# A change to a kernel

A Trainium2 kernel in Tile. Each change is traced through the code before it is run; then its result is given, and at the end why.

## The inputs

From the reference program:

~~~python
kernel_name = 'mk_gnn_ffn_d4_gnn_r32_0f6aa9'
~~~

The reference program's inputs, by name, type and shape:

~~~text
x: float32 [3125, 256]
src: int32 [53125]
dst: int32 [53125]
edge_attr_64: float32 [53125, 64]
edge_type_8: int32 [53125]
L0_gnn_g0: float32 [256]
L0_gnn_b0: float32 [256]
L0_gnn_W1a: float32 [256, 256]
L0_gnn_b1a: float32 [256]
L0_gnn_g1: float32 [256]
L0_gnn_bt1: float32 [256]
L0_gnn_W1b: float32 [256, 256]
L0_gnn_b1b: float32 [256]
L0_gnn_W2a: float32 [256, 256]
L0_gnn_b2a: float32 [256]
L0_gnn_g2: float32 [256]
L0_gnn_bt2: float32 [256]
L0_gnn_W2b: float32 [256, 256]
L0_gnn_b2b: float32 [256]
L0_ffn_W_fx: float32 [256, 512]
L0_ffn_b_fx: float32 [512]
L0_ffn_W_x: float32 [256, 512]
L0_ffn_b_x: float32 [512]
L0_ffn_W_slice: float32 [64, 64]
L0_ffn_b_slice: float32 [64]
L0_ffn_W_q: float32 [64, 64]
L0_ffn_W_k: float32 [64, 64]
L0_ffn_W_v: float32 [64, 64]
L0_ffn_W_out: float32 [512, 256]
L0_ffn_b_out: float32 [256]
L0_ffn_temperature: float32 [1, 8, 1, 1]
L1_gnn_W: float32 [256, 256]
L1_gnn_att_src: float32 [4, 64]
L1_gnn_att_dst: float32 [4, 64]
L1_gnn_bias: float32 [256]
L1_gnn_lin_w: float32 [256, 256]
L1_gnn_lin_b: float32 [256]
L1_ffn_Wr: float32 [256, 8]
L1_ffn_br: float32 [8]
L1_ffn_ln_g: float32 [8, 256]
L1_ffn_ln_b: float32 [8, 256]
L1_ffn_W1: float32 [8, 256, 1024]
L1_ffn_b1: float32 [8, 1024]
L1_ffn_W2: float32 [8, 1024, 256]
L1_ffn_b2: float32 [8, 256]
L2_gnn_W1: float32 [256, 576]
L2_gnn_b1: float32 [256]
L2_gnn_W2: float32 [256, 256]
L2_gnn_b2: float32 [256]
L2_gnn_W_ih: float32 [768, 256]
L2_gnn_b_ih: float32 [768]
L2_gnn_W_hh: float32 [768, 256]
L2_gnn_b_hh: float32 [768]
L2_ffn_router_w: float32 [32, 256]
L2_ffn_router_b: float32 [32]
L2_ffn_W1: float32 [32, 256, 64]
L2_ffn_b1: float32 [32, 64]
L2_ffn_W2: float32 [32, 64, 256]
L2_ffn_b2: float32 [32, 256]
L3_gnn_basis: float32 [4, 256, 256]
L3_gnn_w_comp: float32 [8, 4]
L3_gnn_bias: float32 [256]
L3_ffn_router_w1: float32 [256, 128]
L3_ffn_router_b1: float32 [128]
L3_ffn_router_w2: float32 [128, 6]
L3_ffn_router_b2: float32 [6]
L3_ffn_expert_w1: float32 [6, 256, 256]
L3_ffn_expert_b1: float32 [6, 256]
L3_ffn_expert_w2: float32 [6, 256, 256]
L3_ffn_expert_b2: float32 [6, 256]
L3_ffn_expert_w3: float32 [6, 256, 256]
L3_ffn_expert_b3: float32 [6, 256]
~~~

## The kernel

This version passes the check below. Parts that the changes do not touch are left out, as marked.

~~~python
from contextlib import ExitStack
import concourse.bass as bass
import concourse.tile as tile
from concourse import mybir
from concourse.masks import make_identity
from concourse._compat import with_exitstack
F32 = mybir.dt.float32
F32R = mybir.dt.float32r
BF16 = mybir.dt.bfloat16
I32 = mybir.dt.int32
U32 = mybir.dt.uint32
AF = mybir.ActivationFunctionType
# ... lines 13 to 19 left out
P = 128
NT = 25
NP = NT * P
# ... lines 23 to 36 left out
def graph_kernel(ctx: ExitStack, tc: tile.TileContext, a: dict, out: bass.AP):
# ... lines 38 to 94 left out
    before = const.tile([P, P], F32, name="before", tag="before")
# ... lines 96 to 249 left out
    RE = 68
# ... lines 251 to 255 left out
    etab = table("edges", NS_ * P, RE)
# ... lines 257 to 266 left out
    def empty_slots(z, j0, j1):
        for j in range(j0, j1):
            i = nc.sync.dma_start(etab[j * SL * P:(j + 1) * SL * P, :].rearrange("(p b r) w -> p b (r w)", p=P, b=2),
                                  z[:, None, :].to_broadcast([P, 2, SL // 2 * RE]))
# ... lines 271 to 422 left out
    def record(pool, h):
        rec = pool.tile([P, EH, RE], F32, name="rec", tag="rec")
        c, t = h // 2, h % 2 * EH
        nc.sync.dma_start(rec[:, :, 4:RE], a["attr_run"].rearrange("(c p t) f -> c p t f", c=EC, p=P)[c, :, t:t + EH])
# ... lines 427 to 503 left out
            ns = slice(t * P, (t + n) * P)
            for m in range(KC):
                nc.scalar.activation(xT[:, m, ns], xT[:, m, ns], AF.Identity, bias=sc[:, m, 1:2], scale=sc[:, m, 0:1])
            hs = halves(work, [P, KC, 512], "h0")
            split(hs[0][:, :, :n * P], hs[1][:, :, :n * P], xT[:, :, ns])
            node_product(psum, u, t, n, hs, w1)
    def node_product(psum, u, t, n, hs, w):
        for j in range(n):
            js = slice(j * P, (j + 1) * P)
            po = psum.tile([P, D], F32, name="po", tag="po")
            chained(po, three([lambda c, h=h: h[:, c, js] for h in hs], [lambda c, w_=w_: w_[:, c, :] for w_ in w]))
            split(u[0][:, t + j, :], u[1][:, t + j, :], po)
    def one_hots(work, e, n):
        o = work.tile([P, 2, n, P], BF16, name="oab", tag=f"oab{n}", bufs=3)
        nc.vector.tensor_tensor(o, lane_b[:, None, None, :].to_broadcast([P, 2, n, P]),
                                e.rearrange("p n k -> p k n").unsqueeze(3).to_broadcast([P, 2, n, P]), ALU.is_equal)
        return o
    def count_block(work, psum, g, i, A):
        t, n = GRP[g]
        pa = psum.tile([P, 512], F32, name="pa", tag="pa")
        v = ends.rearrange("p (j i) k -> p j i k", i=SL)
        o = one_hots(work, v[:, t:t + n, i, 0:2], n)
        for j in range(n):
            pairs = [(o[:, 0, j, :], o[:, 1, j, :])]
            if i == t + j:
                r = one_hots(work, v[:, t + j, NT:SL, 0:2], 1)
                pairs += [(ident_b, ident_b), (r[:, 0, 0, :], r[:, 1, 0, :])]
            chained(pa[:, j * P:(j + 1) * P], pairs)
        nc.scalar.copy(A, pa[:, :n * P])
    def aggregate(psum, g, u, block, zT, bias, st):
        t, n = GRP[g]
        pz = [psum.tile([P, 512], F32, name=f"pz{m}", tag=f"pz{m}") for m in range(KC)]
        for i in range(NT):
            A = block(i)
            for m in range(KC):
                for k in range(2):
                    nc.tensor.matmul(pz[m][:, :n * P], lhsT=u[k][:, i, m * P:(m + 1) * P], rhs=A,
                                     start=(i == 0 and k == 0), stop=(i == NT - 1 and k == 1))
        for m in range(KC):
            nc.scalar.activation(zT[:, m, t * P:(t + n) * P], pz[m][:, :n * P], AF.Identity, bias=bias[:, m:m + 1])
            node_stats(st, m, g, zT)
    def gin_hidden(pool, work, zT, st, gam, bet):
        sc = pool.tile([P, KC, 2], F32, name="zc", tag="zc")
        for m in range(KC):
            nc.vector.tensor_copy(sc[:, m, :], batch_scale(st[:, m], gam[:, m:m + 1], bet[:, m:m + 1]))
        def group(t, n):
            ns = slice(t * P, (t + n) * P)
            for m in range(KC):
                nc.scalar.activation(zT[:, m, ns], zT[:, m, ns], AF.Relu, bias=sc[:, m, 1:2], scale=sc[:, m, 0:1])
            hs = halves(work, [P, KC, 512], "hz")
            split(hs[0][:, :, :n * P], hs[1][:, :, :n * P], zT[:, :, ns])
            return hs
        return group
    def gin_fast(s2, rpool):
        with tc.tile_pool(name="ginz", bufs=1) as zpool:
            zT = zpool.tile([P, KC, NP], F32, name="zT", tag="zT")
            st = zpool.tile([P, KC, 7, 6], F32, name="zst", tag="zst")
            u = halves(zpool, [P, NT, D], "u")
            five = {}
            with tc.tile_pool(name="gk", bufs=1) as keep:
                with tc.tile_pool(name="ends0", bufs=1) as pool:
                    state, *more = edge_ends(keep, pool)
                with tc.tile_pool(name="sortp", bufs=2, space=PSUM) as psum, tc.tile_pool(name="gi", bufs=1) as pool, \
                        tc.tile_pool(name="gsw", bufs=1) as swork, \
                        tc.tile_pool(name="giw", bufs=1) as iwork:
                    v = gin_vectors(zpool)
                    w1 = split_weight(pool, pool, a["L0_gnn_W1a"], "w1a")
                    z = keep.tile([P, SL // 2 * RE], F32, name="z", tag="z")
                    nc.gpsimd.memset(z, -1.0)
                    empty_slots(z, 0, 5)
                    recs = [record(rpool, h) for h in range(2)]
                    empty_slots(z, 5, 8)
                    chunk = sort_edges(swork, psum, state, *more)
                    empty_source = empty_sources(keep.tile([P, QT, RE], F32, name="zs", tag="zs"))
                    for c in range(EC):
                        chunk(c)
                        if c == 0:
                            gin_input(pool, iwork, psum, v, u, w1, zT)
                        for h in (2 * c, 2 * c + 1):
                            if h + 2 < 2 * EC:
# ... lines 584 to 590 stand in the diff
                            if READY[g] == c:
                                load_ends(g)
                    window_starts(swork, psum, state)
                    nc.vector.tensor_reduce(doubt[:, 0:1], state["bad"], AX.X, ALU.max)
                with tc.tile_pool(name="gap", bufs=2, space=PSUM) as psum, tc.tile_pool(name="gw", bufs=2) as work:
                    def counted(g, i):
                        t, n = GRP[g]
                        if i % 5 == 0:
                            five[0] = work.tile([P, 5, 512], F32R, name="A5", tag="A5", bufs=3)
                        A = five[0][:, i % 5, :n * P]
                        count_block(work, psum, g, i, A)
                        if i % 5 == 4:
                            nc.scalar.dma_start(acnt[i - 4:i + 1, :, t * P:(t + n) * P].rearrange("i p d -> p i d"),
                                                five[0][:, :, :n * P].bitcast(F32))
                        return A
                    for g in range(7):
                        aggregate(psum, g, u, lambda i: counted(g, i), zT, v["b1a"], st)
                with tc.tile_pool(name="erp", bufs=2, space=PSUM) as psum, tc.tile_pool(name="erw", bufs=2) as work:
                    end_rows(psum, work)
                    window_targets()
            with tc.tile_pool(name="gm", bufs=1) as pool, tc.tile_pool(name="gmw", bufs=2) as work, \
                    tc.tile_pool(name="gmp", bufs=2, space=PSUM) as psum:
                w1b, w2a = (split_weight(pool, pool, a[f"L0_gnn_W{k}"], f"w{k}") for k in ("1b", "2a"))
                hidden = gin_hidden(pool, work, zT, st, v["g1"], v["bt1"])
                for t, n in GRP:
                    hs = hidden(t, n)
                    h1 = work.tile([P, KC, 512], F32, name="h1", tag="h1")
                    for m in range(KC):
                        ms = slice(m * P, (m + 1) * P)
                        ph = psum.tile([P, 512], F32, name="ph", tag="ph")
                        chained(ph[:, :n * P], three([lambda c, w_=w_: w_[:, c, ms] for w_ in w1b],
                                                     [lambda c, h=h: h[:, c, :n * P] for h in hs]))
                        nc.scalar.activation(h1[:, m, :n * P], ph[:, :n * P], AF.Relu, bias=v["b1b"][:, m:m + 1])
                    h1s = halves(work, [P, KC, 512], "h1s")
                    split(h1s[0][:, :, :n * P], h1s[1][:, :, :n * P], h1[:, :, :n * P])
                    node_product(psum, u, t, n, h1s, w2a)
            with tc.tile_pool(name="g2w", bufs=2) as work, tc.tile_pool(name="g2p", bufs=2, space=PSUM) as psum, \
                    tc.tile_pool(name="s2w", bufs=1) as swork, tc.tile_pool(name="s2p", bufs=1, space=PSUM) as spsum:
                source_ends(s2, swork)
                chunk = sort_sources(s2, swork, spsum)
                send = send_sources(rpool, s2)
                def stored(g, i):
                    t, n = GRP[g]
                    if i % 5 == 0:
                        five[0] = work.tile([P, 5, 512], F32R, name="A5", tag="A5", bufs=3)
                        nc.sync.dma_start(five[0][:, :, :n * P].bitcast(F32),
                                          acnt[i:i + 5, :, t * P:(t + n) * P].rearrange("i p d -> p i d"))
                    return five[0][:, i % 5, :n * P]
                chunk(0)
                for g in range(7):
                    send()
                    chunk(g + 1)
                    aggregate(psum, g, u, lambda i: stored(g, i), zT, v["b2a"], st)
                send()
            with tc.tile_pool(name="gn", bufs=1) as pool, tc.tile_pool(name="gnw", bufs=2) as work, \
                    tc.tile_pool(name="gnp", bufs=4, space=PSUM) as psum:
                w2b = split_weight(pool, pool, a["L0_gnn_W2b"], "w2b")
                b2b = split_row(pool, pool, a["L0_gnn_b2b"], "b2b")
                hidden = gin_hidden(pool, work, zT, st, v["g2"], v["bt2"])
                for t, n in GRP:
                    hs = hidden(t, n)
                    for j in range(n):
                        js = slice(j * P, (j + 1) * P)
                        po = psum.tile([P, D], F32, name="po", tag="po")
                        chained(po, three([lambda c, h=h: h[:, c, js] for h in hs],
                                          [lambda c, w_=w_: w_[:, c, :] for w_ in w2b]) + [(ones2, b2b)])
                        add_relu(t + j, po)
    NQ, QT = 2 * NT, 10
    qtab = table("by_source", NQ * QT * P, RE)
    def empty_sources(z):
        nc.gpsimd.memset(z, 0.0)
# ... lines 662 to 669 stand in the diff
            nc.sync.dma_start(si[:, k, :].rearrange("p (c t) -> p c t", c=EC),
                              a[f"{s}_run"][0:EP].rearrange("(c p t) -> p c t", c=EC, p=P))
        hi = work.tile([P, ET], I32, name="hi2", tag="hi2")
        nc.vector.tensor_single_scalar(hi, si[:, 0, :], 6, op=ALU.arith_shift_right)
        nc.vector.tensor_copy(s2["half"], hi)
        nc.vector.tensor_single_scalar(hi, si[:, 0, :], 63, op=ALU.bitwise_and)
        nc.vector.tensor_copy(s2["place"], hi)
        nc.vector.tensor_copy(s2["to"], si[:, 1, :])
    def sort_sources(s2, work, psum):
        K = NQ
        total = work.tile([P, K], F32, name="tot2", tag="tot2")
        nc.vector.memset(total, 0.0)
        over = work.tile([P, ECT], F32, name="over2", tag="over2")
        nc.vector.memset(over, 0.0)
        def chunk(c):
            cs = slice(c * ECT, (c + 1) * ECT)
            oh = work.tile([P, ECT, K], BF16, name="oh", tag="oh")
            nc.vector.tensor_tensor(oh, iota[:, None, :K].to_broadcast([P, ECT, K]),
                                    s2["half"][:, cs].unsqueeze(2).to_broadcast([P, ECT, K]), ALU.is_equal)
            run, part = running(work, oh, K)
            cnt = work.tile([P, K], F32, name="cnt2", tag="cnt2")
            nc.vector.tensor_copy(cnt, part[:, 4, :])
            ps = psum.tile([P, 512], F32, name="pfx2", tag="pfx2")
            chained(ps[:, :K], [(upper, cnt), (ones, total)])
            nc.vector.tensor_tensor(total, total, cnt, ALU.add)
            bi = work.tile([P, 2, K], I32, name="bi", tag="bi")
            nc.vector.tensor_copy(bi[:, 0, :], ps[:, :K])
            nc.vector.tensor_single_scalar(bi[:, 1, :], bi[:, 0, :], 4, op=ALU.arith_shift_right)
            nc.vector.tensor_single_scalar(bi[:, 0, :], bi[:, 0, :], 15, op=ALU.bitwise_and)
            bb = work.tile([P, 2, K], BF16, name="bb", tag="bb")
            nc.vector.tensor_copy(bb, bi)
            nc.vector.tensor_tensor(part[:, 0:4, :], part[:, 0:4, :], bb[:, 0:1, :].to_broadcast([P, 4, K]), ALU.add)
            nc.vector.tensor_tensor(run, run, part[:, 0:4, :].unsqueeze(2).to_broadcast([P, 4, ECT // 4, K]), ALU.add)
            nc.vector.tensor_tensor(run, run, oh.rearrange("p (b t) k -> p b t k", b=4), ALU.mult)
            rk = work.tile([P, 2, ECT], F32, name="rk2", tag="rk2")
            nc.vector.tensor_reduce(rk[:, 0, :], run.rearrange("p b t k -> p (b t) k"), AX.X, ALU.add)
            nc.vector.tensor_tensor(oh, oh, bb[:, 1:2, :].to_broadcast([P, ECT, K]), ALU.mult)
            nc.vector.tensor_reduce(rk[:, 1, :], oh, AX.X, ALU.add)
            nc.vector.scalar_tensor_tensor(rk[:, 0, :], rk[:, 1, :], 16.0, rk[:, 0, :], op0=ALU.mult, op1=ALU.add)
            nc.vector.tensor_single_scalar(rk[:, 1, :], rk[:, 0, :], float(QT * P), op=ALU.is_ge)
            nc.vector.tensor_tensor(over, over, rk[:, 1, :], ALU.max)
            nc.vector.scalar_tensor_tensor(rk[:, 0, :], s2["half"][:, cs], float(QT * P), rk[:, 0, :],
                                           op0=ALU.mult, op1=ALU.add)
            nc.vector.scalar_tensor_tensor(rk[:, 0, :], rk[:, 1, :], float(FAR), rk[:, 0, :], op0=ALU.mult, op1=ALU.add)
            nc.vector.tensor_copy(s2["row"][:, cs], rk[:, 0, :])
            if c == EC - 1:
                nc.vector.tensor_reduce(doubt[:, 1:2], over, AX.X, ALU.max)
        return chunk
    def send_sources(pool, s2):
        n = 2 * EC
        recs = [record(pool, h) for h in range(2)]
        done = iter(range(n))
        def send():
            for h in (next(done), next(done)):
                if h + 2 < n:
                    recs.append(record(pool, h + 2))
                hs = slice(h * EH, (h + 1) * EH)
                rec = recs[h]
                nc.gpsimd.memset(rec[:, :, 2:4], 0.0)
                nc.gpsimd.tensor_copy(rec[:, :, 0:1], s2["place"][:, hs].unsqueeze(2))
                nc.gpsimd.tensor_copy(rec[:, :, 1:2].bitcast(I32), s2["to"][:, hs].unsqueeze(2))
                for t in range(EH):
                    apart(put_rows(qtab, s2["row"][:, h * EH + t:h * EH + t + 1], rec[:, t, :], NQ * QT * P), qtab)
        return send
    def msg_fast():
        ptab = dram.tile([2, NP, D], F32, name="msg_p", tag="msg_p")
        qrow = table("msg_q", NP, D)
        rtab = table("msg_r", NP, D + 2)
        with tc.tile_pool(name="msg", bufs=1) as keep:
            hmv = keep.tile([P, NT, 2], F32, name="hmv", tag="hmv")
            xs = halves(keep, [P, KC, NP], "mx")
            with tc.tile_pool(name="msgx", bufs=1) as xp, tc.tile_pool(name="msgw", bufs=2) as work, \
                    tc.tile_pool(name="msgp", bufs=2, space=PSUM) as psum:
                w1 = [split_weight(xp, work, a["L2_gnn_W1T"][k * D:(k + 1) * D, :], f"mw{k}") for k in range(2)]
                b1 = split_row(xp, xp, a["L2_gnn_b1"], "mb1")
                mv = ln_stats(X, NT)
                nc.vector.tensor_copy(hmv, mv)
                for t, n in GRP:
                    xl = work.tile([P, 4, D], F32, name="xl", tag="xl")
                    for j in range(n):
# ... lines 750 to 767 left out
            with tc.tile_pool(name="mw", bufs=1) as wp, tc.tile_pool(name="me", bufs=2) as work, \
# ... lines 769 to 783 left out
                for h in range(NQ):
# ... lines 785 to 787 left out
                    rec = work.tile([P, QT, RE + 64], F32, name="rec", tag="rec", bufs=3)
                    nc.sync.dma_start(rec[:, :, 0:RE], qtab[h * QT * P:(h + 1) * QT * P, :].rearrange("(t p) w -> p t w", p=P))
                    g = work.tile([P, QT, D], F32, name="g", tag="g", bufs=3)
                    for t in range(QT):
                        gather(g[:, t, :], qrow, rec[:, t, 1:2].bitcast(I32))
                    oS = rec[:, :, RE:RE + 64].bitcast(F32R)
                    nc.vector.tensor_tensor(oS, iota[:, None, :].to_broadcast([P, QT, 64]),
                                            rec[:, :, 0:1].to_broadcast([P, QT, 64]), ALU.is_equal)
                    L = work.tile([P, QT, P], F32R, name="L", tag="L")
                    lo = work.tile([64, QT, P], F32R, name="lo", tag="lo")
                    for q in range(0, QT, 4):
                        n = min(4, QT - q)
                        pt = psum.tile([P, 4, P], F32, name="pt", tag="pt")
                        for r in range(n):
                            nc.tensor.transpose(pt[:, r, :], rec[:, q + r, 4:RE + 64], ident)
# ... lines 803 to 805 left out
                    for q in range(0, QT, 2):
# ... lines 807 to 817 left out
                        for r in range(2):
                            nc.tensor.matmul(pa[:, 0:D + 2], lhsT=oS[:, q + r, :], rhs=m[:, r, :],
                                             start=(q + r == 0), stop=False)
                            nc.tensor.matmul(pa[:, 0:D], lhsT=oS[:, q + r, :], rhs=ml[:, r, :],
                                             start=False, stop=(q + r == QT - 1))
# ... lines 823 to 1250 left out
    def slice_attention():
# ... lines 1252 to 1263 left out
        with ExitStack() as st:
# ... lines 1265 to 1268 left out
            with tc.tile_pool(name="slx", bufs=1) as xpool:
                with tc.tile_pool(name="slp", bufs=2, space=PSUM) as psum:
# ... lines 1271 to 1288 left out
                    xT, _ = ln_turned(xpool, work, psum, "slxT")
# ... lines 1290 to 1376 left out
    def gat_general():
# ... lines 1378 to 1392 left out
        with tc.tile_pool(name="gat", bufs=1) as pool, tc.tile_pool(name="gatw", bufs=2) as work, \
# ... lines 1394 to 1400 left out
            xT, _ = ln_turned(pool, work, psum, "gatxT")
# ... lines 1402 to 1493 left out
    def msg_general():
# ... lines 1495 to 1503 left out
        ptab, qtab = table("msg_p", NP, D), table("msg_q", NP, D)
# ... lines 1505 to 1507 left out
        with tc.tile_pool(name="msg", bufs=1) as keep:
            with tc.tile_pool(name="msgw", bufs=2) as work, tc.tile_pool(name="msgp", bufs=2, space=PSUM) as psum:
                xT, mv = ln_turned(keep, work, psum, "msgxT")
                for t, n in GRP:
                    for tab, k0, bias in ((ptab, 0, mb1), (qtab, 2, None)):
# ... lines 1513 to 1525 left out
            def message(pool, psum, t):
# ... lines 1527 to 1532 left out
                gather(gq, qtab, col["dst"][:, t:t + 1])
# ... lines 1534 to 1585 left out
    def rel_general():
# ... lines 1587 to 1604 left out
        with tc.tile_pool(name="rel", bufs=1) as pool, tc.tile_pool(name="relw", bufs=2) as work, \
# ... lines 1606 to 1617 left out
            xT, _ = ln_turned(pool, work, psum, "relxT")
# ... lines 1619 to 1748 left out
    def moe_eight():
        E8, G, MG = 8, 256, 32
        tab, dtab = sorted_table("e8_rows", MG * G), table("e8_out", NP, D)
        with tc.tile_pool(name="moe", bufs=1) as keep:
# ... lines 1753 to 1833 left out
    def moe_thirty_two():
        E32, MG = 32, 56
        tab, dtab = sorted_table("e32_rows", MG * P), table("e32_out", NP, D)
        with tc.tile_pool(name="top1", bufs=1) as keep:
            with tc.tile_pool(name="top1r", bufs=1) as pool, tc.tile_pool(name="top1w", bufs=2) as work, \
# ... lines 1839 to 1857 left out
                _, tf = best(pool, lg, 32)
# ... lines 1859 to 1887 left out
    def moe_six():
        E6, G, MG = 6, 256, 30
        tab, dtab = sorted_table("e6_rows", MG * G), table("e6_out", NP, D)
        with tc.tile_pool(name="top2", bufs=1) as keep:
# ... lines 1892 to 2090 left out
~~~

## The check

Each version is built for the chip and then run in the instruction-level simulator with its race detector on. The run must end, and the outputs must be finite and agree with the reference within bounds. A version can fail by a data race, a semaphore race, a deadlock, NaN or inf, wrong values, a read of memory that it has not written, or a refusal by the build. The simulator fills memory that was never written with NaN and refuses most reads of bytes that still belong to an earlier tile. Tile gives a tile its slot at its first write; tiles of one tag take their slots in the order in which the code first writes them, while other ready work may be reordered; a deadlock over slots is found when the kernel is built. The race detector takes semaphore waits and drains, with what follows from them, as order. Queue order serves between TensorE's matmuls and transposes, except in the row-tile case below; on another engine it does not order a compute instruction's write after an earlier compute instruction's read, whatever the distance. It also counts as data races, when nothing orders them, two engines on one PSUM bank and 32-partition quadrant, reads included; two matmuls from different row tiles of one tiling mode into one bank and quadrant; and two Pool instructions in which different Q7 cores both read or both write the same 16 partitions, the cores being counted from each operand's start partition. A wait on an engine's compute instruction covers its earlier compute instructions. Most reads of SBUF or PSUM bytes last written under another tensor's name are refused, padding included.

## Change 1, to the kernel above

~~~diff
--- before.py
+++ after.py
@@ -584,7 +584,7 @@
                                 recs.append(record(rpool, h + 2))
                             if h % 2 == 0 and c + 2 < EC:
                                 empty_slots(z, TO[c + 1] + 1, TO[c + 2] + 1)
-                            for _ in range(2 * c):
+                            for _ in range(2):
                                 next(empty_source, None)
                             send_edges(recs[h], h, state)
                         for g in range(7):
@@ -662,8 +662,9 @@
         nc.gpsimd.memset(z[:, :, 0:1], -1.0)
         zf = z.rearrange("p b w -> p (b w)")
         for k in range(25):
-            yield nc.sync.dma_start(qtab.rearrange("(p k b r) w -> p k b (r w)", p=P, k=25, r=QT)[:, k],
-                                    zf[:, None, :].to_broadcast([P, 2, QT * RE]))
+            i = nc.sync.dma_start(qtab.rearrange("(p k b r) w -> p k b (r w)", p=P, k=25, r=QT)[:, k],
+                                  zf[:, None, :].to_broadcast([P, 2, QT * RE]))
+            yield tc.keep_in_program_order(i)
     def source_ends(s2, work):
         si = work.tile([P, 2, ET], I32, name="si2", tag="si2")
         for k, s in enumerate(("src", "dst")):
~~~

### Trace

1. Hunks.
- Hunk 1, `gin_fast`: `range(2 * c)` becomes `range(2)` before each `send_edges(recs[h], h, state)`. It sets how often `next(empty_source, None)` runs, so which of the 25 `qtab` fills is issued where, and when `zs` is first written.
- Hunk 2, `empty_sources`: the yielded DMA is first bound to `i`; then `tc.keep_in_program_order(i)` is called and its result yielded. Out and in operands are textually the same.

2. Are all 25 fills still issued?
- EC: `send_sources` has `n = 2 * EC` halves. `send()` takes two and is called 7 + 1 = 8 times, so EC = 8. `chunk(g + 1)` ending at 7 agrees with `c == EC - 1`.
- Old: 4c fills per chunk: 0, 4, 8, 12 give 24 by c = 3, and the 25th falls at c = 4.
- New: 4 per chunk. c = 0 issues k = 0..3 (h = 0: 0, 1; h = 1: 2, 3). c = 3 issues k = 12..15. c = 5 ends with k = 23. c = 6, h = 12 issues k = 24, and its second `next` runs off the loop and returns the default None. c = 7 gets four Nones.
- 25 of 25 are issued, so no part of `qtab` loses its fill.

3. Do the fills cover the table? `qtab` has NQ * QT * P = 50 * 10 * 128 = 64000 rows. The view has p = 128, k = 25, b = 2, r = 10: 64000. One fill has [128, 2, 680] floats; the source is `zf[:, None, :]`, 10 * 68 = 680, broadcast over 2. Shapes agree. Partition dim 0 comes first on the SBUF side, and the repeat of step 0 is on the source, which the Trainium skill allows in its DMA page. Each destination element is named once.

4. Who writes `zs` before the first fill? The generator body starts at the first `next`, formerly at c = 1, h = 2, now at c = 0, h = 0. It then runs `nc.gpsimd.memset(z, 0.0)` and `nc.gpsimd.memset(z[:, :, 0:1], -1.0)`, both before k = 0. Tile tracks write-after-write between the memsets and read-after-write into the DMA. The tile comes from `keep`, open across the whole loop, and tag `zs` has one tile only, so the earlier first write meets no earlier owner within its tag. The tile's size is unchanged at 2720 bytes a partition, so no space sum is needed.

5. Could a fill now overtake, or be overtaken by, the real rows? The rows come from `put_rows(qtab, ...)` in `send_sources`, called after the `gm` pools, long after c = 6. The fills remain earlier in the code, so the dependency from fill to scatter has the same direction. `apart` acts on the scatter and its body is left out; the change does not touch its call. The scatter also follows `source_ends` and `chunk(0)`. Whether `apart` keeps the edge to the fills cannot be read here, but the fills still reach Tile as `dma_start` writes to `qtab`.

6. Can pinning to program order close a cycle?
- The suspect is the SP queue: `record(rpool, h + 2)` waits for a `rec` slot, then `empty_slots`, then two fills, then `send_edges(recs[h])`.
- At h = 0: load 2, `empty_slots` (c = 0), fills 0 and 1, then the edges of 0. The fills need only the two Pool memsets.
- At h = 6: load 8, `empty_slots`, fills 12 and 13.
- At h = 12: load 14, then fill 24.
- Each fill's wait points backwards in program order: fill to memset. A fill held behind a blocked load delays the queue, but the releases come from Pool work that needs no fill. On Pool the new place of the memsets is before `send_edges(recs[0])`, and they wait on no reader of their own. If load h + 2 needed the send of half h, it would already be unsatisfiable at that point in the code, whatever the fills do; the depth of `rpool` is left out. No cycle through a fill appears.

7. Is the new call legal? `tc.keep_in_program_order` appears in no other printed line. `empty_slots` also binds `i = nc.sync.dma_start(...)`, and the line that uses it is left out. The method's existence and return value cannot be confirmed. The return value does not matter: `next(empty_source, None)` discards it. An ordering-only call removes no data edge by its name; that stays the remaining doubt.

8. Engines and PSUM: no compute operand changes, and a DMA from SBUF to DRAM issued from SP without cast is ordinary HWDGE. A fill's descriptors number at most a few hundred, far below 65,535 per engine. No PSUM bank is involved.

9. Weighing: the count closes at 25 of 25, the shapes close, and the fills' waits point backwards. The riskiest new access is the earlier fill of `qtab` from `zs` at c = 0, closed by the two memsets that precede the loop in the generator. What remains is the unseen builder call and a slot cycle it might make. The forecast is a pass.

Verdict before the run: it passes the check (chance of passing: 80 in 100).

### Result

The version passed the check.

## Why change 1 passed

A near version produced NaN or inf:

~~~text
NonfiniteError: by_source_115 has 2720 nan elements, 3.125%
~~~

From that version to this one:

~~~diff
--- before.py
+++ after.py
@@ -585,6 +585,6 @@
                             if h % 2 == 0 and c + 2 < EC:
                                 empty_slots(z, TO[c + 1] + 1, TO[c + 2] + 1)
-                                for _ in range(2):
-                                    next(empty_source, None)
+                            for _ in range(2):
+                                next(empty_source, None)
                             send_edges(recs[h], h, state)
                         for g in range(7):
~~~

The change could most easily have broken in the number of fills. `empty_sources` yields one DMA per `next`, and only `for k in range(25)` fills together cover all of `qtab`: 128 × 25 × 20 = 64000 rows, which is NQ * QT * P. The new `for _ in range(2):` stands beside the `if`, so it runs for each of the 16 halves. That is 32 calls to `next(empty_source, None)`, enough for all 25 fills, the last at h = 12. EC = 8 follows from the eight `send()` calls and `n = 2 * EC`. The rule is from the code and the check: the message pass loads every row of `qtab`, so every row must have been written.

The near version has the same two lines inside `if h % 2 == 0 and c + 2 < EC:`. That condition holds for six halves, so 12 fills run and k = 12 to 24 are never issued. The message fits this: 2720 is 40 rows of 68, and 3.125% of 1280 × 68 = 87040, one load of `rec` from `qtab`. Likely it is the load of h = 0: if the real records cover the gaps below row 1000 and stop by row 1240, exactly rows 1240 to 1279 stay NaN. The edge counts are not printed, so this reading is likely, not proved.

On a chip. No chip run of this version is shown, and a pass in the simulator leaves that open.

The trace in hindsight. The forecast was right. Step 2 decided it by counting 25 of 25, and the near version's NaN confirms that count as the real risk. Step 9 instead names "the earlier fill of `qtab` from `zs` at c = 0" as riskiest; the near version's fault is missing fills. Step 6 concluded "No cycle through a fill appears" while the depth of `rpool` is left out, so it rested on a guess; the pass settles it for the build. Its claim that a load h + 2 needing the send of half h "would already be unsatisfiable" is also too strong: the check lets other ready work be reordered, so that send could go ahead of the waiting load. The pass also settles that `tc.keep_in_program_order` is accepted, the doubt of step 7, and leaves no fault from `apart` in step 5 in the simulated run.

To carry over. When a change moves or recounts the calls that drive a generator of initialising DMAs, count the calls under every enclosing condition and compare them with the generator's length, because a skipped yield leaves table rows unwritten for a later load.
